# A change to a kernel

A Trainium2 kernel in raw Bass. Each change is traced through the code before it is run; then its result is given, and at the end why.

## The inputs

From the reference program:

~~~python
kernel_name = 'mk_gnn_ffn_d2_gnn_r8_6d3f58'
~~~

The reference program's inputs, by name, type and shape:

~~~text
x: float32 [1250, 512]
src: int32 [41250]
dst: int32 [41250]
edge_attr_512: float32 [41250, 512]
L0_gnn_Wm: float32 [512, 512]
L0_gnn_bm: float32 [512]
L0_gnn_Wu: float32 [512, 1024]
L0_gnn_bu: float32 [512]
L0_gnn_gamma: float32 [512]
L0_gnn_beta: float32 [512]
L0_ffn_router_w: float32 [8, 512]
L0_ffn_w1_all: float32 [8, 256, 512]
L0_ffn_b1_all: float32 [8, 256]
L0_ffn_w2_all: float32 [8, 512, 256]
L0_ffn_b2_all: float32 [8, 512]
L1_gnn_eps: float32 []
L1_gnn_W1: float32 [512, 1024]
L1_gnn_b1: float32 [1024]
L1_gnn_g1: float32 [1024]
L1_gnn_be1: float32 [1024]
L1_gnn_W2: float32 [1024, 512]
L1_gnn_b2: float32 [512]
L1_gnn_g2: float32 [512]
L1_gnn_be2: float32 [512]
L1_ffn_gfc1_w: float32 [512, 512]
L1_ffn_gfc1_b: float32 [512]
L1_ffn_gfc2_w: float32 [8, 512]
L1_ffn_gfc2_b: float32 [8]
L1_ffn_W1: float32 [256, 512]
L1_ffn_b1: float32 [256]
L1_ffn_W2: float32 [512, 256]
L1_ffn_b2: float32 [512]
L1_ffn_ln_g: float32 [512]
L1_ffn_ln_b: float32 [512]
L1_ffn_tv_W1: float32 [8, 256, 512]
L1_ffn_tv_b1: float32 [8, 256]
L1_ffn_tv_W2: float32 [8, 512, 256]
L1_ffn_tv_b2: float32 [8, 512]
L1_ffn_tv_ln_g: float32 [8, 512]
L1_ffn_tv_ln_b: float32 [8, 512]
~~~

## The kernel

This version passes the check below. Parts that the changes do not touch are left out, as marked.

~~~python
from contextlib import ExitStack
import concourse.bass as bass
from concourse import mybir
F32 = mybir.dt.float32
F32R = mybir.dt.float32r
F16 = mybir.dt.float16
BF16 = mybir.dt.bfloat16
I32 = mybir.dt.int32
U32 = mybir.dt.uint32
ALU = mybir.AluOpType
ACT = mybir.ActivationFunctionType
AX = mybir.AxisListType.X
P = 128
NODES, D, EDGES = 1250, 512, 41250
TILES, TP = 10, 125
KT = D // P
GROUP = 4
SLOTS = 3
WIN = 20
BATCHES = -(-EDGES // (GROUP * P))
TABLE = BATCHES + 7
ROWS_IN = BATCHES + SLOTS
NPAD = 1280
SRC_PAD = 1250
QSTEP = 2000
STEPS = 64
VISITS_MAX = (BATCHES * STEPS + 2) // SLOTS
HOT = 32
SIDE = 13
TO_INT = 12582912.0
EXPERTS, FF = 8, 256
HID = 1024
EPS = 1e-5
MERGE = 0.03
COLS = [(0, 417), (417, 417), (834, 416)]
NC3 = len(COLS)
ADDED_LAST = 2
SPANS = [(0, 500), (500, 500), (1000, 250)]
F32R_SAFE = 2048
CONVERT = ("act", "dve", "act", "dve", "act", "dve", "act", "pool", "pool", "pool")
BANKS = 8
VEC = {}
# ... lines 43 to 47 left out
NVEC = _at
# ... lines 49 to 74 left out
def h3_jobs():
    jobs = []
    hidden = [("gate_hidden", o, c) for c in range(NC3) for o in range(KT)]
    for t in range(TILES):
        jobs.append(("h3_T", t))
        if t + BANKS < TILES:
            jobs.append(("gin_T", t + BANKS))
        if hidden and (COLS[hidden[0][2]][0] + COLS[hidden[0][2]][1] - 1) // TP <= t:
            jobs.append(hidden.pop(0))
    return jobs + hidden
def norm_calls():
    calls = [("h0", t) for t in range(TILES)]
    for t in range(TILES):
        calls += [("update", t), ("x1", t)]
    calls += [("x2", t) for t in range(TILES)] + [("up", h) for h in range(8)] + [("down", h) for h in range(KT)]
    calls += [("x3", t) for t in range(TILES)] + [("y", t) for t in range(TILES)]
    return {call: n for n, call in enumerate(calls)}
def gnn_ffn_kernel(nc, a, out, counts):
    job_number = psum_jobs()
    norm_number = norm_calls()
    with ExitStack() as ctx:
        def sb(name, shape, dt=F32):
            return ctx.enter_context(nc.sbuf_tensor(name, shape, dt))
        def sem(name):
            return ctx.enter_context(nc.semaphore(name))
        XR = sb("X", [P, TILES * D])
        H = sb("H", [TP, TILES, D])
        HT = sb("HT", [P, KT, NODES])
        with nc.sbuf_tensor("AT", [P, TILES * NPAD], F32R) as AT:
            pass
        late = sb("late", [P, TILES * NPAD])
        U = sb("U", [P, 8 * NODES])
        W = sb("W", [P, 8192])
        rows = sb("rows", [TP, 3, D])
        with nc.sbuf_tensor("hi", [P, GROUP, D], F32R) as hi, nc.sbuf_tensor("lo", [P, GROUP, D], F32R) as lo:
            pass
        spare = sb("spare", [P, 2 * GROUP * D])
        ident = sb("ident", [P, P])
        vec = sb("vec", [P, NVEC])
        small = sb("small", [P, 208])
        rng = sb("rng", [2, TABLE + 8], I32)
        AT3 = AT[0:TP, :].rearrange("p (s n) -> p s n", s=TILES)
        ATX = late[0:TP, :].rearrange("p (s n) -> p s n", s=TILES)
        def view(region, at, parts, *shape):
            n = 1
            for s in shape:
                n *= s
            v = region[0:parts, at:at + n]
            if len(shape) == 2:
                return v.rearrange("p (a b) -> p a b", a=shape[0])
            return v
        X = view(XR, 0, TP, TILES, D)
        ZT = view(U, 0, P, KT, NPAD)
        UP = KT * NPAD
        def slot_view(region, at, n, s):
            return region[:, at + s * n:at + (s + 1) * n]
        edge_rows = [XR[:, 0:GROUP * D], XR[:, GROUP * D:2 * GROUP * D], spare[:, 0:GROUP * D]]
        src_hot = [slot_view(spare, 2048, 250, s).bitcast(BF16).rearrange("p (j n) -> p j n", j=GROUP) for s in range(SLOTS)]
        key_hot = [slot_view(spare, 2800, 400, s).bitcast(BF16).rearrange("p (j n) -> p j n", j=GROUP) for s in range(SLOTS)]
        dst_hot = [slot_view(XR, 4096, 128, s).rearrange("p (j n) -> p j n", j=GROUP) for s in range(SLOTS)]
        sums = [slot_view(XR, 4480, 128, s) for s in range(SLOTS)]
        keys = [slot_view(XR, 4864, 8, s) for s in range(SLOTS)]
        NT = TABLE * GROUP
        idx = W[:, 6144:6144 + 2 * NT].bitcast(I32)
        quot = view(W, 6848, P, NT)
        dst_f = view(U, UP, P, NT)
        src_f = view(U, UP + 352, P, NT)
        key_all = view(U, UP + 704, P, TABLE, 2 * GROUP)
        src_rem = view(U, UP + 1408, P, NT)
        iota_key = view(U, UP + 1760, P, TILES * WIN)
        iota_src = view(U, UP + 1960, P, TP)
        iota_dst = view(U, UP + 2085, P, HOT)
        step_base = view(U, UP + 2117, P, STEPS)
        b_min = view(U, UP + 2181, P, TABLE)
        b_max = view(U, UP + 2269, P, TABLE)
        base_wide = view(U, UP + 2357, TABLE, P)
        above = view(U, UP + 2485, TABLE, STEPS)
        starts_after = view(U, 7680, BATCHES, BATCHES)
        covers = view(U, 7768, BATCHES, BATCHES)
        joint_w = view(U, UP, P, KT, D)
        joint_b = view(W, 0, TP, D)
        bmB = view(W, 7424, P, KT, P)
        degB = view(W, 6144, P, NODES)
        recB = view(XR, 0, P, NODES)
        hidden = [view(U, s * 2 * NODES, P, 2, NODES) for s in range(2)]
        gateT = view(U, 0, EXPERTS, NODES)
        gate = view(U, UP + 2100, TP, TILES, EXPERTS)
        probs = view(U, UP + 2200, TP, TILES, EXPERTS)
        top_v = view(U, UP + 2300, TP, TILES, EXPERTS)
        top_i = U[0:TP, UP + 2400:UP + 2480].bitcast(U32).rearrange("p (t e) -> p t e", t=TILES)
        top_f = view(U, UP + 2500, TP, TILES, EXPERTS)
        pick = view(U, UP + 2600, TP, TILES, EXPERTS)
        pick2 = view(U, UP + 2700, TP, TILES, EXPERTS)
        iota8 = sb("iota8", [TP, EXPERTS])
        rtmp = view(U, UP + 2810, TP, TILES)
# ... lines 170 to 173 left out
        UT = view(U, 0, P, 8, NODES)
# ... lines 175 to 195 left out
        psum = [ctx.enter_context(nc.psum_tensor(f"psum{b}", [P, 512], F32)) for b in range(BANKS)]
# ... lines 197 to 204 left out
        some = sb("some", [TP, TILES])
        rng_f = sb("rng_f", [2, TABLE])
        zeros = sb("zeros", [P, D], BF16)
        ones_r = sb("ones_r", [P, P], F32R)
        ch_stats = small[:, 16:34]
        ch_mv = small[:, 34:36]
        ch_rstd = small[:, 36:37]
        ch_ve = small[:, 37:38]
        minus_half = small[:, 38:39]
        no_bias = small[:, 39:40]
        gsum = small[:, 40:52]
        ghm = small[:, 52:56]
        gB = small[:, 56:64]
        g9 = small[:, 64:65]
        lnc = small[0:EXPERTS + 1, 65:66]
        b1m = small[:, 66:68]
        pair_b1 = small[:, 74:78]
        eps1 = small[0:TP, 68:69]
        eps_in = small[0:TP, 69:70]
        depth = small[0:1, 12:13]
        over = small[0:1, 13:14].bitcast(I32)
        stat = small[0:TABLE, 70:72]
        visits_f = small[0:1, 72:73]
        ones = small[:, 80:208]
        def Q(t):
            return job_number[t]
        idx_in, x_in, vec_in, wmsg_in, wupd_in, rows_in = (sem(n) for n in (
            "idx_in", "x_in", "vec_in", "wmsg_in", "wupd_in", "rows_in"))
        consts = sem("consts")
        dve, act, pool = sem("dve_step"), sem("act_step"), sem("pool_step")
        tables = sem("tables")
        table_T = sem("table_T")
        rng_ready = sem("rng_ready")
        zeroed = sem("zeroed")
        ones_r_set = sem("ones_r_set")
        h0_ready, h0_T, h0_copied = sem("h0_ready"), sem("h0_T"), sem("h0_copied")
        rows_landed = [sem(f"edge_rows_landed{s}") for s in range(SLOTS)]
        keys_ready = [sem(f"keys_ready{s}") for s in range(SLOTS)]
        hot_ready = [sem(f"hot_ready{s}") for s in range(SLOTS)]
        sums_full = [sem(f"sums_full{s}") for s in range(SLOTS)]
        sums_copied = [sem(f"sums_copied{s}") for s in range(SLOTS)]
        sums_T = [sem(f"sums_T{s}") for s in range(SLOTS)]
        counts_full = [sem(f"counts_full{s}") for s in range(SLOTS)]
        flushed = [sem(f"flushed{s}") for s in range(SLOTS)]
        bank_full = [sem(f"bank_full{b}") for b in range(BANKS)]
        bank_free = [sem(f"bank_free{b}") for b in range(BANKS)]
        landed = {n: sem(f"{n}_landed") for n in (
            "router_w", "moe_b2", "w1", "w2", "tv_w1", "tv_w2", "ffn_small")}
        moe_in = [sem(f"moe_weights_landed{s}") for s in range(2)]
        cover_ready, cover_full = sem("cover_ready"), sem("cover_full")
        counts_done, counts_safe, counts_stored, counts_restored = (sem(n) for n in (
            "counts_done", "counts_safe", "counts_stored", "counts_restored"))
        converted = {n: sem(f"converted_by_{n}") for n in ("act", "dve", "pool")}
        var_ready, inv_std_ready = sem("var_ready"), sem("inv_std_ready")
        mean_ready, bmB_ready = sem("mean_ready"), sem("bmB_ready")
        gelu_in, gelu_done = sem("gelu_in"), sem("gelu_done")
        h1_ready, pair_b1_set = sem("h1_ready"), sem("pair_b1_set")
        logits_in, exp_done, gate_ready = sem("logits_in"), sem("exp_done"), sem("gate_ready")
        xh_done, bias_done = sem("xh_done"), sem("bias_done")
        over_ready = sem("over_ready")
        split_hi, split_lo, split_used = sem("split_hi"), sem("split_lo"), sem("split_used")
        h2_ready, h3_ready = sem("h2_ready"), sem("h3_ready")
        up_norm, up_done = sem("up_norm"), sem("up_done")
        down_norm, down_done = sem("down_norm"), sem("down_done")
        gsum_done, ghm_ready, g_ready = sem("gsum_done"), sem("ghm_ready"), sem("g_ready")
        w1m_ready, w2m_ready, out_ready, stored = (sem(n) for n in (
            "w1m_ready", "w2m_ready", "out_ready", "stored"))
        shift_ready = sem("shift_ready")
        y_scaled, y_ready, last_ready = sem("y_scaled"), sem("y_ready"), sem("last_ready")
        class Place:
            def __init__(self, eng, with_base=False):
                self.eng = eng
                self.batch, self.step, self.steps, self.more = (
                    eng.alloc_register(n) for n in ("batch", "step", "steps", "more"))
                eng.reg_mov(self.batch, 0)
                eng.reg_mov(self.step, 0)
                self.load()
            def at(self):
                return self.eng.snap(self.batch, min_val=0, max_val=ROWS_IN - 1)
            def load(self):
                self.eng.reg_load(self.steps, rng[0:1, bass.ds(self.at(), 1)])
            def advance(self):
                eng = self.eng
                eng.reg_add(self.step, self.step, 1)
                eng.reg_sub(self.more, self.steps, self.step)
                eng.reg_alu(self.more, self.more, 1, ALU.min)
                eng.reg_mul(self.step, self.step, self.more)
                eng.reg_add(self.batch, self.batch, 1)
                eng.reg_sub(self.batch, self.batch, self.more)
                self.load()
        def rounds(eng):
            eng.wait_ge(rng_ready, 1)
            return eng.value_load(rng[0:1, TABLE:TABLE + 1], min_val=BATCHES // SLOTS, max_val=VISITS_MAX)
        def wait_converted(eng, s):
            eng.wait_ge(converted[CONVERT[s]], CONVERT[0:s + 1].count(CONVERT[s]))
        def in_place(s):
            return AT3[:, s, 0:NODES], ATX[:, s, 0:NODES]
        def full(eng, job, loops=0):
            n = Q(job)
            eng.wait_ge(bank_full[n % BANKS], loops + (n // BANKS + 1))
        def emptied(eng, job):
            n = Q(job)
            eng.wait_ge(bank_free[n % BANKS], n // BANKS + 1)
        def spans_under(c, w, spans):
            return [q for q, (c0, w0) in enumerate(spans) if c0 < c + w and c < c0 + w0]
        def bank(job):
            return psum[Q(job) % BANKS]
        def frees(ins, job):
            ins.then_inc(bank_free[Q(job) % BANKS], 1)
        def tile(ap, t):
            return ap[:, :, t * TP:(t + 1) * TP]
        def half_slot(eng, layer, k):
            n = layer * 2 * TILES + k
            if n >= 2 * GROUP:
                eng.wait_ge(split_used, n - 2 * GROUP + 1)
            return n % (2 * GROUP)
        block = ctx.enter_context(nc.Block())
        @block.sync
        def _(sp):
            def load_rows(s, first):
                sp.dma_start(edge_rows[s], a["edge_attr"][bass.ds(first, GROUP * P), :]
                             .rearrange("(p j) d -> p (j d)", j=GROUP)).then_inc(rows_landed[s], 16)
            sp.dma_start(idx, a["edges"]).then_inc(idx_in, 16)
# ... lines 328 to 334 left out
            def one_round(i):
                for s in range(SLOTS):
                    if not (isinstance(i, int) and i == 0 and s == 0):
                        sp.wait_ge(counts_full[s], i + 1)
                        load_rows(s, sp.snap(place.at() * (GROUP * P)))
                    place.advance()
# ... lines 341 to 403 left out
        def _(pl):
            pl.memset(ident[:, :], 0.0).then_inc(pool, 1)
            pl.memset(minus_half, -0.5).then_inc(pool, 1)
            pl.wait_ge(pool, 2)
            pl.affine_select(out=ident[:, :], in_=ident[:, :], compare_op=ALU.not_equal, fill=1.0, base=0,
                             pattern=[[-1, P]], channel_multiplier=1).then_inc(consts, 1)
            pl.iota(step_base, pattern=[[WIN, STEPS]], base=0, channel_multiplier=0,
                    allow_small_or_imprecise_dtypes=True).then_inc(consts, 1)
            pl.iota(iota_src, pattern=[[1, TP]], base=0, channel_multiplier=0,
                    allow_small_or_imprecise_dtypes=True).then_inc(consts, 1)
            pl.iota(iota_key, pattern=[[QSTEP, TILES], [1, WIN]], base=0, channel_multiplier=0,
                    allow_small_or_imprecise_dtypes=True).then_inc(consts, 1)
            pl.iota(iota_dst, pattern=[[1, HOT]], base=0, channel_multiplier=0,
                    allow_small_or_imprecise_dtypes=True).then_inc(consts, 1)
            pl.iota(iota8[:, :], pattern=[[1, EXPERTS]], base=0, channel_multiplier=0,
                    allow_small_or_imprecise_dtypes=True).then_inc(consts, 1)
            pl.memset(U[:, 0:KT * NPAD], 0.0).then_inc(zeroed, 1)
            for s in range(4):
# ... lines 422 to 424 left out
            def inv_std(name, i):
                pl.wait_ge(var_ready, norm_number[name, i] + 1)
                if name in ("up", "down"):
                    o, v = ch_rstd, ch_ve
                else:
                    o, v = ln_rs[:, i:i + 1], ln_ve[:, i:i + 1]
                pl.tensor_tensor(o, v, minus_half[0:v.shape[0], :], ALU.pow).then_inc(inv_std_ready, 1)
            def scale_and_shift(name, t):
                inv_std(name, t)
                pl.wait_ge(inv_std_ready, norm_number[name, t] + 1)
                pl.tensor_tensor(ln_nb[:, t:t + 1], ln_nm[:, t:t + 1], ln_rs[:, t:t + 1], ALU.mult).then_inc(shift_ready, 1)
# ... lines 436 to 446 left out
            pl.wait_ge(pool, 3)
            pl.tensor_scalar(eyeps, ident[0:TP, 0:TP], eps1, None, ALU.mult).then_inc(pool, 1)
            for t in range(TILES):
                scale_and_shift("x2", t)
            for t in range(TILES):
                pl.wait_ge(h2_ready, t + 1)
                pl.tensor_tensor(X[:, t, :], X[:, t, :], H[:, t, :], ALU.add).then_inc(xh_done, 1)
            for name, n_out in (("up", 8), ("down", KT)):
                for h in range(n_out):
                    inv_std(name, h)
            for t in range(TILES):
                scale_and_shift("x3", t)
            emptied(pl, ("rows", 0))
            emptied(pl, ("rows", 2))
            for t in range(TILES):
                pl.wait_ge(h3_ready, t + 1)
                emptied(pl, ("h3_T", t))
                pl.tensor_tensor(H[:, t, :], H[:, t, :], rows[:, 0, :], ALU.add).then_inc(bias_done, 1)
                pl.tensor_tensor(X[:, t, :], X[:, t, :], rows[:, 2, :], ALU.add).then_inc(bias_done, 1)
            for t in range(TILES + 1):
                if t < TILES:
                    inv_std("y", t)
                if 1 <= t <= TILES - ADDED_LAST:
                    pl.wait_ge(y_ready, t)
                    pl.tensor_tensor(X[:, t - 1, :], X[:, t - 1, :], H[:, t - 1, :], ALU.add).then_inc(out_ready, 1)
        @block.scalar
        def _(ac):
            ac.wait_ge(dve, 2)
            nc.scalar.activation(ones_r[:, :], ones, ACT.Copy).then_inc(ones_r_set, 1)
            for s in range(4, TILES):
                nc.scalar.activation(ATX[:, s, :], zeros[0:TP, 0:1].broadcast_to([TP, NPAD]), ACT.Copy).then_inc(zeroed, 1)
            ac.wait_ge(vec_in, 32)
            def normalized(layer, t, src, ready):
                ac.wait_ge(shift_ready, layer * TILES + t + 1)
                nc.scalar.activation(H[:, t, :], src, ACT.Identity, scale=ln_rs[:, t:t + 1],
                                     bias=ln_nb[:, t:t + 1]).then_inc(ready, 1)
            def copy_sums(s, i):
                ac.wait_ge(sums_full[s], i + 1)
                ac.wait_ge(sums_T[s], i + 1)
                nc.scalar.activation(sums[s], psum[s][:, 0:P], ACT.Copy).then_inc(sums_copied[s], 1)
            def split_half(layer, k):
                r, s = divmod(k, TILES)
                at = half_slot(ac, layer, k)
                if layer * 2 * TILES + k >= 2 * GROUP:
                    ac.wait_ge(split_lo, layer * 2 * TILES + k - 2 * GROUP + 1)
                nc.scalar.activation(hi_half[0:TP, at, :], H[:, s, r * 256:(r + 1) * 256], ACT.Copy).then_inc(split_hi, 1)
            n_rounds = rounds(ac)
            for i in range(SIDE):
                for s in range(SLOTS):
                    copy_sums(s, i)
                if 1 <= i <= TILES:
                    normalized(0, i - 1, H[:, i - 1, :], h0_ready)
                if i >= 3:
                    t = i - 3
                    ac.wait_ge(h0_T, t + 1)
                    nc.scalar.activation(tile(HT, t), psum[7][:, 0:KT * TP].rearrange("p (k n) -> p k n", k=KT),
                                         ACT.Copy).then_inc(h0_copied, 1)
            with ac.Fori(SIDE, n_rounds) as i:
                for s in range(SLOTS):
                    copy_sums(s, i)
            ac.wait_ge(counts_safe, 1)
            for s in range(TILES):
                if CONVERT[s] == "act":
                    to, ex = in_place(s)
                    nc.scalar.activation(to, ex, ACT.Copy).then_inc(converted["act"], 1)
            for k in range(2 * GROUP):
                split_half(0, k)
            for k in range(KT):
                job = ("joint_w", k)
                full(ac, job)
                frees(nc.scalar.activation(joint_w[:, k, :], bank(job)[:, :], ACT.Copy), job)
            full(ac, ("joint_b",))
            frees(nc.scalar.activation(joint_b, bank(("joint_b",))[0:TP, :], ACT.Copy), ("joint_b",))
            for q in range(3):
                w = min(4, TILES - 4 * q) * TP
                full(ac, ("deg", q))
                frees(nc.scalar.activation(degB[:, q * 500:q * 500 + w], bank(("deg", q))[:, 0:w], ACT.Copy), ("deg", q))
            for k in range(2 * GROUP, 2 * TILES):
                split_half(0, k)
            for t in range(TILES + 2):
# ... lines 527 to 529 left out
                if t >= 2:
                    job = ("h1_T", t - 2)
                    full(ac, job)
                    frees(nc.scalar.activation(tile(HT, t - 2), bank(job)[:, 0:KT * TP].rearrange("p (k n) -> p k n", k=KT),
                                               ACT.Copy), job)
            emptied(ac, ("router",))
            nc.scalar.activation(probs, probs, ACT.Exp).then_inc(exp_done, 1)
            with ac.Fori(0, EXPERTS // 2) as pair:
                n = Q(("moe_hidden", 1, 1, NC3 - 1))
                ac.wait_ge(bank_free[n % BANKS], pair * 4 + (n // BANKS - 3))
                nc.scalar.activation(pair_b1, vec[:, bass.ds(pair * 4 + VEC["moe_b1"][0], 4)], ACT.Copy)\
                    .then_inc(pair_b1_set, 1)
                ac.wait_ge(pair_b1_set, pair + 1)
# ... lines 543 to 550 left out
            for q in range(3):
                w = min(4, TILES - 4 * q) * TP
                job = ("gate_T", q)
                full(ac, job)
                frees(nc.scalar.activation(gateT[:, q * 500:q * 500 + w], bank(job)[0:EXPERTS, 0:w], ACT.Copy), job)
            for k in range(TILES + 5):
                for t in (0, 1) if k == 0 else (k + 1,):
# ... lines 558 to 562 left out
            for r in range(2):
                for q, (c, w) in enumerate(SPANS):
                    for f in range(2):
                        job = ("gin", r, q, f)
                        full(ac, job)
                        frees(nc.scalar.activation(HT[:, 2 * r + f, c:c + w], bank(job)[:, 0:w], ACT.Copy), job)
                if r == 0:
                    for k in range(TILES + 5, 2 * TILES):
# ... lines 571 to 587 left out
            for job in h3_jobs():
                if job[0] == "h3_T":
# ... lines 590 to 593 left out
                    frees(nc.scalar.activation(tile(HT, job[1]), bank(job)[:, 0:KT * TP].rearrange("p (k n) -> p k n", k=KT),
                                               ACT.Copy), job)
                if job[0] == "gate_hidden":
                    _, o, q = job
# ... lines 598 to 601 left out
            for r in range(3):
                full(ac, ("rows", r))
                frees(nc.scalar.activation(rows[:, r, :], bank(("rows", r))[0:TP, :], ACT.Copy), ("rows", r))
            full(ac, ("b1m",))
            frees(nc.scalar.activation(b1m, bank(("b1m",))[:, 0:2], ACT.Copy), ("b1m",))
            emptied(ac, ("b1m",))
            for m in range(2):
# ... lines 609 to 619 left out
        def _(ve):
# ... lines 621 to 623 left out
            def did(ins):
                steps[0] += 1
                ins.then_inc(dve, 1)
            def settle():
                ve.wait_ge(dve, steps[0])
            def chain(ins):
                did(ins)
                settle()
            def layer_norm_stats(src, t, negated=False):
                chain(nc.vector.bn_stats(ln_st[:, t, :], src))
                chain(nc.vector.bn_aggr(ln_mv[:, t, :], ln_st[:, t, :]))
                if negated:
                    nc.vector.tensor_scalar(ln_nm[:, t:t + 1], ln_mv[:, t, 0:1], -1.0, None, ALU.mult)
                nc.vector.tensor_scalar(ln_ve[:, t:t + 1], ln_mv[:, t, 1:2], EPS, None, ALU.add).then_inc(var_ready, 1)
            def normalize(dst, src, name, t):
                ve.wait_ge(inv_std_ready, norm_number[name, t] + 1)
                return nc.vector.tensor_scalar(dst, src, ln_mv[:, t, 0:1], ln_rs[:, t:t + 1], ALU.subtract, ALU.mult)
# ... lines 641 to 644 left out
            did(nc.vector.memset(lnc[:, :], 1.0 - EXPERTS * MERGE))
            settle()
            did(nc.vector.memset(lnc[0:EXPERTS, :], MERGE))
            def by_batch(v):
                return v.rearrange("p (b j) -> p b j", j=GROUP)
            ve.wait_ge(idx_in, 16)
            did(nc.vector.tensor_copy(dst_f, idx[:, 0:NT]))
            chain(nc.vector.tensor_copy(src_f, idx[:, NT:2 * NT]))
            did(nc.vector.tensor_reduce(b_min, by_batch(dst_f), AX, ALU.min))
            nc.vector.tensor_reduce(b_max, by_batch(dst_f), AX, ALU.max).then_inc(tables, 1)
            chain(nc.vector.tensor_scalar(quot, src_f, 1.0 / TP, 0.5 / TP - 0.5, ALU.mult, ALU.add))
            chain(nc.vector.tensor_scalar(quot, quot, TO_INT, TO_INT, ALU.add, ALU.subtract))
            did(nc.vector.scalar_tensor_tensor(out=src_rem, in0=quot, scalar=-float(TP), in1=src_f,
                                               op0=ALU.mult, op1=ALU.add))
            did(nc.vector.tensor_scalar(key_all[:, :, 0:GROUP], by_batch(quot), float(QSTEP), None, ALU.mult))
            low, high, span = stat[:, 1:2], small[0:TABLE, 73:74], small[0:TABLE, 14:15]
            ve.wait_ge(table_T, 1)
            chain(nc.vector.tensor_reduce(low, psum[0][0:TABLE, 0:P], AX, ALU.min))
            chain(nc.vector.tensor_reduce(high, psum[1][0:TABLE, 0:P], AX, ALU.max))
            nc.vector.tensor_copy(base_wide, low.broadcast_to([TABLE, P])).then_inc(tables, 1)
            chain(nc.vector.tensor_tensor(span, high, low, ALU.subtract))
            ve.wait_ge(consts, 6)
            chain(nc.vector.tensor_scalar(above, step_base[0:TABLE, :], span, None, ALU.is_le))
            nc.vector.tensor_reduce(stat[:, 0:1], above, AX, ALU.add).then_inc(tables, 1)
            ve.wait_ge(table_T, 2)
            chain(nc.vector.tensor_tensor(key_all[:, :, GROUP:2 * GROUP], by_batch(dst_f),
                                          psum[2][:, 0:TABLE].unsqueeze(2).broadcast_to([P, TABLE, GROUP]), ALU.subtract))
            did(nc.vector.tensor_tensor(key_all[:, :, 0:GROUP], key_all[:, :, 0:GROUP], key_all[:, :, GROUP:2 * GROUP], ALU.add))
            ve.wait_ge(table_T, 3)
            did(nc.vector.tensor_copy(rng[:, 0:TABLE], psum[3][0:2, 0:TABLE]))
            chain(nc.vector.tensor_reduce(visits_f, psum[3][0:1, 0:BATCHES], AX, ALU.add))
            chain(nc.vector.tensor_scalar(visits_f, visits_f, 1.0 / SLOTS, 1.0 / SLOTS, ALU.mult, ALU.add))
            chain(nc.vector.tensor_scalar(visits_f, visits_f, TO_INT, TO_INT, ALU.add, ALU.subtract))
            nc.vector.tensor_copy(rng[0:1, TABLE:TABLE + 1], visits_f).then_inc(rng_ready, 1)
            n_rounds = rounds(ve)
            place = Place(ve)
            low_reg = ve.alloc_register("window_low")
            window = [ve.alloc_register(f"window{s}") for s in range(SLOTS)]
            def hots(s, i):
                b = place.at()
                step = ve.snap(place.step, min_val=0, max_val=STEPS - 1)
                ve.wait_ge(counts_full[s], i + 1)
                nc.vector.tensor_scalar(keys[s], key_all[:, bass.ds(b, 1), :].rearrange("p b j -> p (b j)"),
                                        step_base[:, bass.ds(step, 1)], None, ALU.subtract).then_inc(keys_ready[s], 1)
                nc.vector.tensor_tensor(src_hot[s], iota_src.unsqueeze(1).broadcast_to([P, GROUP, TP]),
                                        src_rem[:, bass.ds(b * GROUP, GROUP)].unsqueeze(2).broadcast_to([P, GROUP, TP]),
                                        ALU.is_equal)
                ve.wait_ge(keys_ready[s], i + 1)
                for j in range(GROUP):
                    nc.vector.tensor_scalar(key_hot[s][:, j, :], iota_key, keys[s][:, j:j + 1], None, ALU.is_equal)
                nc.vector.tensor_tensor(dst_hot[s], iota_dst.unsqueeze(1).broadcast_to([P, GROUP, HOT]),
                                        keys[s][:, GROUP:2 * GROUP].unsqueeze(2).broadcast_to([P, GROUP, HOT]),
                                        ALU.is_equal).then_inc(hot_ready[s], 1)
                ve.reg_load(low_reg, rng[1:2, bass.ds(b, 1)])
                ve.reg_mul(window[s], place.step, WIN)
                ve.reg_add(window[s], window[s], low_reg)
                place.advance()
            def flush(s, i):
                at = ve.snap(window[s], min_val=0, max_val=NODES - 1)
                ve.wait_ge(flushed[s - 1], i + 1 + (s > 0))
                ve.wait_ge(counts_full[s], i + 2)
                into = ATX[:, :, bass.ds(at, WIN)]
                nc.vector.tensor_tensor(into, psum[SLOTS + s][0:TP, 0:TILES * WIN].rearrange("p (q w) -> p q w", q=TILES), into, ALU.add)
                ve.wait_ge(sums_T[s], i + 2)
                into = ZT[:, :, bass.ds(at, WIN)]
                nc.vector.tensor_tensor(into, psum[s][:, P:2 * P].rearrange("p (k w) -> p k w", k=KT)[:, :, 0:WIN], into,
                                        ALU.add).then_inc(flushed[s], 1)
            def one_round(i):
                for s in range(SLOTS):
                    hots((s + 1) % SLOTS, i if s < SLOTS - 1 else i + 1)
                    flush(s, i)
            hots(0, 0)
            lows = psum[2][0:BATCHES, 0:BATCHES]
            chain(nc.vector.tensor_scalar(starts_after, lows, stat[0:BATCHES, 1:2], None, ALU.is_ge))
            nc.vector.scalar_tensor_tensor(out=covers, in0=lows, scalar=high[0:BATCHES, :], in1=starts_after,
                                           op0=ALU.is_le, op1=ALU.mult).then_inc(cover_ready, 1)
            ve.wait_ge(zeroed, TILES + 1)
            for i in range(SIDE):
                one_round(i)
                if i == 0:
                    ve.wait_ge(x_in, 16 * TILES)
                if i == 2:
                    ve.wait_ge(cover_full, 1)
                    chain(nc.vector.tensor_reduce(depth, psum[6][0:1, 0:BATCHES], AX, ALU.max))
                    chain(nc.vector.tensor_scalar(depth, depth, float(F32R_SAFE // (GROUP * P)), None, ALU.is_gt))
                    nc.vector.tensor_copy(over, depth).then_inc(over_ready, 1)
                if i < TILES:
                    layer_norm_stats(H[:, i, :], i, negated=True)
            with ve.Fori(SIDE, n_rounds) as i:
                one_round(i)
            for s in range(SLOTS):
                ve.wait_ge(flushed[s], n_rounds + 1)
            ve.sem_inc(counts_done, 1)
            bm = vec[:, VEC["bm"][0]:VEC["bm"][1]]
            ve.wait_ge(vec_in, 32)
            nc.vector.tensor_copy(bmB, bm.unsqueeze(2).broadcast_to([P, KT, P])).then_inc(bmB_ready, 1)
            ve.wait_ge(counts_safe, 1)
            for s in range(TILES):
                if CONVERT[s] == "dve":
                    to, ex = in_place(s)
                    nc.vector.tensor_copy(to, ex).then_inc(converted["dve"], 1)
            def split_half(layer, k):
                r, s = divmod(k, TILES)
                at = half_slot(ve, layer, k)
                ve.wait_ge(split_hi, layer * 2 * TILES + k + 1)
                nc.vector.tensor_tensor(lo_half[0:TP, at, :], H[:, s, r * 256:(r + 1) * 256],
                                        hi_half[0:TP, at, :].bitcast(F32), ALU.subtract).then_inc(split_lo, 1)
# ... lines 752 to 802 left out
            def per_node(v):
                return v.unsqueeze(2).broadcast_to([TP, TILES, EXPERTS])
            chain(nc.vector.tensor_reduce(rtmp, logits, AX, ALU.max))
            frees(nc.vector.tensor_tensor(probs, logits, per_node(rtmp), ALU.subtract), ("router",))
            ve.wait_ge(exp_done, 1)
            chain(nc.vector.tensor_reduce(rsum, probs, AX, ALU.add))
            chain(nc.vector.reciprocal(rsum, rsum))
            chain(nc.vector.tensor_tensor(probs, probs, per_node(rsum), ALU.mult))
# ... lines 811 to 837 left out
            for t in range(TILES + 1):
                if t < TILES:
# ... lines 840 to 842 left out
                    emptied(ve, job)
                    layer_norm_stats(X[:, t, :], t, negated=True)
                if t >= 2:
                    split_half(1, t - 2)
# ... lines 847 to 863 left out
            for t in range(TILES):
# ... lines 865 to 868 left out
                emptied(ve, job)
                layer_norm_stats(X[:, t, :], t, negated=True)
            for o in range(KT):
                for q in range(NC3):
                    emptied(ve, ("gate_hidden", o, q))
            chain(nc.vector.tensor_reduce(ghm, gsum.rearrange("p (o q) -> p o q", o=KT), AX, ALU.add))
            chain(nc.vector.tensor_scalar(ghm, ghm, 1.0 / NODES, None, ALU.mult))
            nc.vector.tensor_copy(ghmB, ghm.unsqueeze(2).broadcast_to([P, KT, P])).then_inc(ghm_ready, 1)
# ... lines 877 to 884 left out
            def hidden_half(v, m):
                return v.rearrange("p (k f) -> p k f", k=KT)[:, :, m * P:(m + 1) * P]
# ... lines 887 to 899 left out
            def residual(t):
                job = ("ffn_out", t)
                full(ve, job)
                ve.wait_ge(bias_done, 2 * t + 2)
                frees(nc.vector.tensor_tensor(H[:, t, :], bank(job)[0:TP, :], H[:, t, :], ALU.add), job)
# ... lines 905 to 913 left out
                nc.vector.tensor_scalar(ln_ve[:, t:t + 1], ln_mv[:, t, 1:2], EPS, None, ALU.add).then_inc(var_ready, 1)
                nc.vector.scalar_tensor_tensor(out=h, in0=h, scalar=ln_mv[:, t, 0:1], in1=rows[:, 1, :],
                                               op0=ALU.subtract, op1=ALU.mult).then_inc(y_scaled, 1)
            for t in range(TILES - ADDED_LAST, TILES):
                ve.wait_ge(y_ready, t + 1)
                nc.vector.tensor_tensor(X[:, t, :], X[:, t, :], H[:, t, :], ALU.add).then_inc(last_ready, 1)
        @block.tensor
        def _(pe):
            for s in range(SLOTS):
                pe.sem_inc(counts_full[s], 1)
                pe.sem_inc(sums_T[s], 1)
            def take(job, loops=0):
                n = Q(job)
                if n >= BANKS:
                    pe.wait_ge(bank_free[n % BANKS], loops + n // BANKS)
                return psum[n % BANKS]
            def fills(ins, job):
                ins.then_inc(bank_full[Q(job) % BANKS], 1)
            def product(job, out_ap, pairs, loops=0):
                take(job, loops)
                for i, (l, r) in enumerate(pairs):
                    mm = nc.tensor.matmul(out_ap, l, r, start=(i == 0), stop=(i == len(pairs) - 1))
                fills(mm, job)
            pe.wait_ge(consts, 1)
            pe.wait_ge(tables, 1)
            nc.tensor.transpose(psum[0][0:TABLE, 0:P], b_min, ident[:, :])
            nc.tensor.transpose(psum[1][0:TABLE, 0:P], b_max, ident[:, :]).then_inc(table_T, 1)
            pe.wait_ge(tables, 2)
            nc.tensor.matmul(psum[2][:, 0:TABLE], base_wide, ident[0:TABLE, 0:TABLE], start=True, stop=True).then_inc(table_T, 1)
            pe.wait_ge(tables, 3)
            nc.tensor.transpose(psum[3][0:2, 0:TABLE], stat, ident[0:TABLE, 0:TABLE]).then_inc(table_T, 1)
            def visit(s, i):
                pe.wait_ge(rows_landed[s], i * 16 + 16)
                pe.wait_ge(hot_ready[s], i + 1)
                pe.wait_ge(flushed[s], i + 1)
                for j in range(GROUP):
                    for f in range(KT):
                        mm = nc.tensor.matmul(psum[s][HOT * f:HOT * (f + 1), 0:P], dst_hot[s][:, j, :],
                                              edge_rows[s][:, j * D + f * P:j * D + (f + 1) * P], start=(j == 0),
                                              stop=(j == GROUP - 1), tile_position=(0, HOT * f))
                mm.then_inc(sums_full[s], 1)
                for j in range(GROUP):
                    mm = nc.tensor.matmul(psum[SLOTS + s][0:TP, 0:TILES * WIN], src_hot[s][:, j, :], key_hot[s][:, j, :],
                                          start=(j == 0), stop=(j == GROUP - 1))
                mm.then_inc(counts_full[s], 1)
                pe.wait_ge(sums_copied[s], i + 1)
                nc.tensor.transpose(psum[s][:, P:2 * P], sums[s], ident[:, :]).then_inc(sums_T[s], 1)
            n_rounds = rounds(pe)
            for i in range(SIDE):
                for s in range(SLOTS):
                    visit(s, i)
                if i == 1:
                    pe.wait_ge(cover_ready, 1)
                    nc.tensor.matmul(psum[6][0:1, 0:BATCHES], ones[0:BATCHES, 0:1], covers, start=True,
                                     stop=True).then_inc(cover_full, 1)
                if 2 <= i <= TILES + 1:
                    t = i - 2
                    pe.wait_ge(h0_ready, t + 1)
                    if t >= 1:
                        pe.wait_ge(h0_copied, t)
                    for f in range(KT):
                        mm = nc.tensor.transpose(psum[7][:, f * TP:(f + 1) * TP], H[:, t, f * P:(f + 1) * P],
                                                 ident[0:TP, 0:TP])
                    mm.then_inc(h0_T, 1)
            with pe.Fori(SIDE, n_rounds) as i:
                for s in range(SLOTS):
                    visit(s, i)
            pe.wait_ge(counts_done, 1)
            pe.wait_ge(h0_copied, TILES)
            pe.wait_ge(wmsg_in, 16)
            pe.wait_ge(wupd_in, 16)
            for i in range(KT):
                job = ("joint_w", i)
                product(job, bank(job)[:, :], [(w_msg[:, k, i * P:(i + 1) * P], w_upd[:, KT + k, :]) for k in range(KT)])
            pe.wait_ge(bmB_ready, 1)
            job = ("joint_b",)
            product(job, bank(job)[0:TP, :], [(bmB[:, k, 0:TP], w_upd[:, KT + k, :]) for k in range(KT)])
            pe.wait_ge(over_ready, 1)
            over_reg = pe.alloc_register("over")
            pe.reg_load(over_reg, over)
            pe.wait_ge(ones_r_set, 1)
            def degrees(left, right):
                for q, (c, w) in enumerate(SPANS):
                    job = ("deg", q)
                    product(job, bank(job)[:, 0:w], [(left[0:TP, :], right[:, s, c:c + w]) for s in range(TILES)])
            def counts_product(name, layer, r):
                many = pe.snap(over_reg, min_val=0, max_val=1)
                with pe.If(many == 0):
# ... lines 1002 to 1005 left out
                    for s in range(TILES):
                        n = (layer * 2 + r) * TILES + s
                        for part, ready in ((hi_half, split_hi), (lo_half, split_lo)):
                            pe.wait_ge(ready, n + 1)
                            for f in range(2):
                                for q, (c, w) in enumerate(SPANS):
                                    job = (name, r, q, f)
                                    opens = s == 0 and part is hi_half
                                    b = take(job) if opens else bank(job)
                                    mm = nc.tensor.matmul(b[:, 0:w], part[0:TP, n % (2 * GROUP), f * P:(f + 1) * P],
                                                          AT3[:, s, c:c + w], start=opens, stop=False, skip_group_check=True)
                        mm.then_inc(split_used, 1)
                with pe.If(many > 0):
                    pe.sem_inc(split_used, TILES)
# ... lines 1020 to 1024 left out
                    for q, (c, w) in enumerate(SPANS):
                        for f in range(2):
                            job = (name, r, q, f)
                            b = take(job)
                            for s in range(TILES):
                                nc.tensor.matmul(b[:, 0:w], H[:, s, (2 * r + f) * P:(2 * r + f + 1) * P],
                                                 ATX[:, s, c:c + w], start=(s == 0), stop=False, skip_group_check=True)
            for r in range(2):
                counts_product("agg_in", 0, r)
                for q, (c, w) in enumerate(SPANS):
                    for f in range(2):
                        job = ("agg_in", r, q, f)
                        fills(nc.tensor.matmul(bank(job)[:, 0:1], zeros[:, 0:P], zeros[:, 0:1], start=False, stop=True,
                                               skip_group_check=True), job)
                if r == 0:
                    job = ("deg_T",)
# ... lines 1041 to 1043 left out
                    for t in range(TILES):
                        mm = nc.tensor.matmul(b[0:TP, t:t + 1], degB[0:1, t * TP:(t + 1) * TP], ones[0:1, 0:1], start=True, stop=True)
                    fills(mm, job)
            for i in range(KT):
                emptied(pe, ("joint_w", i))
            emptied(pe, ("joint_b",))
            def transposed(job, t):
                b = take(job)
                for f in range(KT):
                    mm = nc.tensor.transpose(b[:, f * TP:(f + 1) * TP], H[:, t, f * P:(f + 1) * P], ident[0:TP, 0:TP])
                fills(mm, job)
            def route(t):
                emptied(pe, ("h1_T", t))
                for k in range(KT):
                    mm = nc.tensor.matmul(bank(("router",))[0:TP, t * EXPERTS:(t + 1) * EXPERTS],
                                          HT[:, k, t * TP:(t + 1) * TP], router_w[:, k, :], start=(k == 0), stop=(k == KT - 1))
                return mm
            for t in range(TILES + 2):
                if t < TILES:
# ... lines 1063 to 1097 left out
            for q in range(3):
                job = ("gate_T", q)
                b = take(job)
                for i in range(min(4, TILES - 4 * q)):
                    mm = nc.tensor.transpose(b[0:EXPERTS, i * TP:(i + 1) * TP], gate[:, 4 * q + i, :], ident[0:TP, 0:TP])
                fills(mm, job)
            pe.wait_ge(landed["moe_b2"], 16)
            for q in range(3):
# ... lines 1106 to 1109 left out
            for r in range(2):
# ... lines 1111 to 1113 left out
                for q, (c, w) in enumerate(SPANS):
                    for f in range(2):
                        job = ("gin", r, q, f)
                        for i in range(w // TP):
                            t = c // TP + i
                            mm = nc.tensor.matmul(bank(job)[:, i * TP:(i + 1) * TP], H[:, t, (2 * r + f) * P:(2 * r + f + 1) * P],
                                                  eyeps, start=False, stop=(i == w // TP - 1), skip_group_check=True)
                        fills(mm, job)
            pe.wait_ge(landed["w1"], 16)
            for h in range(8):
# ... lines 1124 to 1134 left out
            for ks in (range(7), range(7, 8)):
                pe.wait_ge(up_done, ks[-1] + 1)
                for job in early:
# ... lines 1138 to 1140 left out
                    for k in ks:
                        mm = nc.tensor.matmul(b[:, 0:w], w2[:, k, o * P:(o + 1) * P], UT[:, k, c:c + w],
                                              start=(k == 0), stop=(k == 7), skip_group_check=True)
                    if ks[-1] == 7:
                        fills(mm, job)
            for o in range(2, KT):
                for q, (c, w) in enumerate(COLS):
# ... lines 1148 to 1150 left out
            def down_T(t, fs):
                for f in fs:
                    mm = nc.tensor.transpose(bank(("gin_T", t))[0:TP, f * P:(f + 1) * P], HT[:, f, t * TP:(t + 1) * TP],
                                             ident[:, :])
                return mm
            pe.wait_ge(down_done, KT - 1)
            for t in range(BANKS):
# ... lines 1158 to 1182 left out
            for k in range(KT):
                nc.tensor.matmul(b[:, 0:EXPERTS], ghmB[:, k, :], gfc2[:, k, :], start=(k == 0), stop=False)
            nc.tensor.matmul(b[:, 0:EXPERTS], ones[0:1, :], gfc2_b, start=False, stop=True)
            for k in range(KT):
                nc.tensor.matmul(b[0:EXPERTS, EXPERTS:EXPERTS + 1], gfc2[:, k, :], ghm[:, k:k + 1], start=(k == 0), stop=False)
            fills(nc.tensor.matmul(b[0:EXPERTS, EXPERTS:EXPERTS + 1], gfc2_b, ones[0:1, 0:1], start=False, stop=True), job)
            pe.wait_ge(g_ready, 1)
            for r in range(3):
# ... lines 1191 to 1194 left out
            for m in range(2):
                mm = nc.tensor.matmul(b[:, m:m + 1], tv_rows[:, m * P:(m + 1) * P], g9[0:EXPERTS + 1, :], start=True, stop=True)
            fills(mm, job)
            fw1 = ffn_w1.rearrange("p (k f) -> p k f", k=KT)
            fw2 = ffn_w2.rearrange("p (k n) -> p k n", k=2)
# ... lines 1200 to 1213 left out
def kernel(**inputs):
# ... lines 1215 to 1218 left out
    def kxm(w):
        return np.ascontiguousarray(w.reshape(-1, P, w.shape[1]).transpose(1, 0, 2))
    def by_partition(i, fill):
        last = np.broadcast_to(fill, (TABLE * GROUP * P - EDGES,)).astype(np.int32)
        return np.concatenate([i, last]).reshape(TABLE, P, GROUP).transpose(1, 0, 2).reshape(P, -1)
    def cols(v):
        return v.reshape(-1, P).T
# ... lines 1226 to 1249 left out
    aps = {n: nc.dram_tensor(f"in_{n}", v.shape, mybir.dt.from_np(v.dtype), kind="ExternalInput").ap()
           for n, v in f.items()}
    out = nc.dram_tensor("out", (NODES, D), F32, kind="ExternalOutput").ap()
    counts = nc.dram_tensor("counts", (TP, TILES * NPAD), F32, kind="Internal").ap()
# ... lines 1254 to 1257 left out
~~~

## The check

Each version is built for the chip and then run in the instruction-level simulator with its race detector on. The run must end, and the outputs must be finite and agree with the reference within bounds. A version can fail by a data race, a semaphore race, a deadlock, NaN or inf, wrong values, a read of memory that it has not written, or a refusal by the build. The simulator fills memory that was never written with NaN and refuses most reads of bytes that still belong to an earlier tile.

## Change 1, to the kernel above

~~~diff
--- before.py
+++ after.py
@@ -132,7 +132,8 @@
         src_hot = [slot_view(spare, 2048, 250, s).bitcast(BF16).rearrange("p (j n) -> p j n", j=GROUP) for s in range(SLOTS)]
         key_hot = [slot_view(spare, 2800, 400, s).bitcast(BF16).rearrange("p (j n) -> p j n", j=GROUP) for s in range(SLOTS)]
         dst_hot = [slot_view(XR, 4096, 128, s).rearrange("p (j n) -> p j n", j=GROUP) for s in range(SLOTS)]
-        sums = [slot_view(XR, 4480, 128, s) for s in range(SLOTS)]
+        sums = [slot_view(U, 8000, D, s) for s in range(SLOTS)]
+        fold = XR[:, 4960:4960 + HOT]
         keys = [slot_view(XR, 4864, 8, s) for s in range(SLOTS)]
         NT = TABLE * GROUP
         idx = W[:, 6144:6144 + 2 * NT].bitcast(I32)
@@ -236,6 +237,7 @@
         table_T = sem("table_T")
         rng_ready = sem("rng_ready")
         zeroed = sem("zeroed")
+        fold_ready = sem("fold_ready")
         ones_r_set = sem("ones_r_set")
         h0_ready, h0_T, h0_copied = sem("h0_ready"), sem("h0_T"), sem("h0_copied")
         rows_landed = [sem(f"edge_rows_landed{s}") for s in range(SLOTS)]
@@ -483,7 +485,7 @@
             def copy_sums(s, i):
                 ac.wait_ge(sums_full[s], i + 1)
                 ac.wait_ge(sums_T[s], i + 1)
-                nc.scalar.activation(sums[s], psum[s][:, 0:P], ACT.Copy).then_inc(sums_copied[s], 1)
+                nc.scalar.activation(sums[s], psum[s][:, :], ACT.Copy).then_inc(sums_copied[s], 1)
             def split_half(layer, k):
                 r, s = divmod(k, TILES)
                 at = half_slot(ac, layer, k)
@@ -676,6 +678,7 @@
             chain(nc.vector.tensor_scalar(visits_f, visits_f, 1.0 / SLOTS, 1.0 / SLOTS, ALU.mult, ALU.add))
             chain(nc.vector.tensor_scalar(visits_f, visits_f, TO_INT, TO_INT, ALU.add, ALU.subtract))
             nc.vector.tensor_copy(rng[0:1, TABLE:TABLE + 1], visits_f).then_inc(rng_ready, 1)
+            nc.vector.tensor_reduce(fold, ident[:, :].rearrange("p (j w) -> p w j", j=GROUP), AX, ALU.add).then_inc(fold_ready, 1)
             n_rounds = rounds(ve)
             place = Place(ve)
             low_reg = ve.alloc_register("window_low")
@@ -707,7 +710,7 @@
                 nc.vector.tensor_tensor(into, psum[SLOTS + s][0:TP, 0:TILES * WIN].rearrange("p (q w) -> p q w", q=TILES), into, ALU.add)
                 ve.wait_ge(sums_T[s], i + 2)
                 into = ZT[:, :, bass.ds(at, WIN)]
-                nc.vector.tensor_tensor(into, psum[s][:, P:2 * P].rearrange("p (k w) -> p k w", k=KT)[:, :, 0:WIN], into,
+                nc.vector.tensor_tensor(into, psum[SLOTS + s][:, 2 * P:3 * P].rearrange("p (k w) -> p k w", k=KT)[:, :, 0:WIN], into,
                                         ALU.add).then_inc(flushed[s], 1)
             def one_round(i):
                 for s in range(SLOTS):
@@ -945,20 +948,22 @@
             def visit(s, i):
                 pe.wait_ge(rows_landed[s], i * 16 + 16)
                 pe.wait_ge(hot_ready[s], i + 1)
+                for j in range(GROUP):
+                    mm = nc.tensor.matmul(psum[s][HOT * j:HOT * (j + 1), :], dst_hot[s][:, j, :], edge_rows[s][:, j * D:(j + 1) * D],
+                                          start=True, stop=True, tile_position=(0, HOT * j))
+                mm.then_inc(sums_full[s], 1)
                 pe.wait_ge(flushed[s], i + 1)
-                for j in range(GROUP):
-                    for f in range(KT):
-                        mm = nc.tensor.matmul(psum[s][HOT * f:HOT * (f + 1), 0:P], dst_hot[s][:, j, :],
-                                              edge_rows[s][:, j * D + f * P:j * D + (f + 1) * P], start=(j == 0),
-                                              stop=(j == GROUP - 1), tile_position=(0, HOT * f))
-                mm.then_inc(sums_full[s], 1)
                 for j in range(GROUP):
                     mm = nc.tensor.matmul(psum[SLOTS + s][0:TP, 0:TILES * WIN], src_hot[s][:, j, :], key_hot[s][:, j, :],
                                           start=(j == 0), stop=(j == GROUP - 1))
                 mm.then_inc(counts_full[s], 1)
                 pe.wait_ge(sums_copied[s], i + 1)
-                nc.tensor.transpose(psum[s][:, P:2 * P], sums[s], ident[:, :]).then_inc(sums_T[s], 1)
+                for f in range(KT):
+                    mm = nc.tensor.matmul(psum[SLOTS + s][:, 2 * P + f * HOT:2 * P + (f + 1) * HOT], sums[s][:, f * P:(f + 1) * P],
+                                          fold, start=True, stop=True)
+                mm.then_inc(sums_T[s], 1)
             n_rounds = rounds(pe)
+            pe.wait_ge(fold_ready, 1)
             for i in range(SIDE):
                 for s in range(SLOTS):
                     visit(s, i)
~~~

### Trace

1. The diff, in order.
 - `sums` moves from XR 4480 (128 columns per slot) to U 8000 with D = 512 columns per slot. `fold` is new, at XR 4960..4992.
 - Semaphore `fold_ready` is new.
 - `copy_sums` (ScalarE) copies all 512 columns of `psum[s]`.
 - VectorE builds `fold` from `ident` and increments `fold_ready`.
 - The ZT half of `flush` reads `psum[SLOTS + s]` columns 256..384 instead of `psum[s]` 128..256.
 - `visit` (TensorE): four matmuls, each 32 partitions x 512 columns, go into `psum[s]` ahead of the `flushed` wait. The transpose becomes four matmuls against `fold` into `psum[SLOTS + s]` columns 256..384.
 - TensorE waits `fold_ready` once before its loop.

2. Placement of `sums`. BATCHES = ceil(41250/512) = 81, TABLE = 88, NT = 352, UP = 5120. Printed views of U used around the loop: ZT 0..5120, dst_f to 5472, src_f to 5824, key_all to 6528, src_rem to 6880, the iotas and step_base to 7301, b_min and b_max to 7477, base_wide to 7605, above to 7669, starts_after 7680..7761, covers 7768..7849. The new slots are 8000..8512, 8512..9024 and 9024..9536, inside 10000 columns. The zeroing memset stops at 5120. Later views such as `joint_w` (5120..7168) come after `counts_done`. Some view definitions are left out, so only printed ones used around the loop are compared; none overlaps.

3. Placement and contents of `fold`. XR has 5120 columns; keys occupy 4864..4888 and dst_hot 4096..4480, so 4960..4992 is free during the loop. `ident[:, :].rearrange("p (j w) -> p w j", j=GROUP)` is [128, 32, 4]; reducing the last axis gives fold[p, w] = 1 exactly when p % 32 == w. Is `ident` written by then? VectorE has passed `ve.wait_ge(consts, 6)`, and the six Pool instructions that increment `consts` include the affine_select. TensorE reads `fold` only after `pe.wait_ge(fold_ready, 1)`. Both ends are closed.

4. Arithmetic. For group j, `psum[s][32j:32j+32, :]` = dst_hot_j^T @ edge_rows_j, with K = 128, M = 32, N = 512 fp32, exactly one 2 KiB bank. Each has start=True and sits in its own quadrant; clearing acts per bank and quadrant, as the Trainium skill's PSUM page says, so no group disturbs another. The fold product for f is out[d, w] = sum over j of sums[32j+w, 128f+d], placed at column 256 + 32f + w. The flush view "p (k w) -> p k w" therefore receives the same [d, k, w] as the old transpose gave. Values are right, and all 128 partitions are written before the copy.

5. Moving the sums matmuls above `pe.wait_ge(flushed[s], i + 1)`: is `psum[s]` free? Its only loop reader is now the ScalarE copy, and visit(s, i-1) already passed `pe.wait_ge(sums_copied[s], i)`. For i = 0, psum[0] and psum[1] held table transposes, read before rng_ready; hots(0,0) comes later on VectorE. psum[2] is read by `starts_after` and `covers`, after hots(0,0), but visit(2,0) waits hot_ready[2] >= 1, which comes from hots(2,0) inside one_round(0), after both reads in VectorE's FIFO. visit(1,0) is likewise behind hots(1,0). Closed by the hot_ready wait.

6. Reuse of inputs. load_rows and hots(s, i) wait counts_full[s] >= i+1; that increment is on the last counts matmul, behind the sums matmuls, and matmuls complete in program order. Overwriting sums[s] is guarded by `ac.wait_ge(sums_T[s], i + 1)`: initial 1 plus i completed fold groups. Both hold at i = 0, i = 6 (values 7) and the dynamic rounds.

7. The next question is whether `psum[SLOTS + s]` survives two products. Counts occupy columns 0..200, fold products 256..384, so the bytes are disjoint. The counts group has ended before the first fold start=True clears the bank's bits; data stays. No numeric damage from the bits.

8. Who else touches that bank while the fold products are written? Take s = 0, i = 0, banks psum[0] and psum[3]. TensorE: sums matmuls, sums_full[0] = 1; `flushed[0]` >= 1; four counts matmuls into psum[3], counts_full[0] = 2 (with the initial 1); `pe.wait_ge(sums_copied[s], i + 1)`; four fold matmuls into psum[3]; sums_T[0] = 2. VectorE in flush(0, 0): `ve.wait_ge(counts_full[s], i + 2)` passes at 2, then it reads `psum[SLOTS + s][0:TP, 0:TILES * WIN]`, bank 3, partitions 0..124. Only after this read does it wait `sums_T[s]` >= 2.

9. Does anything order that read with the fold matmuls? TensorE's one intervening wait is sums_copied[0] >= 1, set by ScalarE. copy_sums waits sums_full[0] and sums_T[0] >= 1, neither coming from this VectorE read. The flushed[0] increment that follows the read is awaited only in visit(0, 1), after the fold matmuls. In the other direction, VectorE's first read needs counts_full only. So neither precedes the other. In the earlier code the transpose wrote psum[s], and this read was of psum[3+s], different banks.

10. Middle and last trips. At s = 1, i = 6: the read passes with counts_full[1] = 8, while folds into psum[4] wait only sums_copied[1] = 7. The `Fori` rounds repeat the pattern, for s = 2 in psum[5] too. Overlap in time is plausible: the 512-column copy begins at sums_full, the counts matmuls run beside it, and the folds follow near the moment the VectorE read of 200 columns begins. The PSUM page warns that TensorE writing and VectorE reading one bank and quadrant at once raise a collision even at disjoint columns, with wrong reads; a semaphore has to separate them by bank. Partitions 0..124 touch all four quadrants, as the folds do.

11. The second flush read, columns 256..384, is after sums_T, so it is ordered with the folds, and the next counts matmuls wait flushed[s]. No deadlock cycle arises: the sums matmuls wait on less than before, and fold_ready is incremented before VectorE enters its loop.

12. Forecast. Layout, arithmetic, fold setup and semaphore counts hold on the printed lines. The fault met first, already in round 0, is the unordered pair in psum[3 + s]: fold matmul writes against the counts read in `flush`. It is a PSUM bank conflict between TensorE and VectorE. The remaining doubt is whether the detector counts same-bank, disjoint-column accesses, or only overlap in simulated time.

Verdict before the run: it fails with a data race (chance of passing: 10 in 100).

### Result

The version failed with a data race.

~~~text
PsumBankConflict: PSUM bank conflict (core 0): DVE READ(psum3) and the earlier PE WRITE(psum3) both use PSUM bank 3, partitions 0-31, and nothing orders them: the earlier instruction is PE instruction #16 and engine DVE is only synchronized with PE instructions through #12.
Prior Instruction I-6607 :  PE Matmult out=[dt.float32@psum3_set+352:[[512, 128], [1, 32]]] in=[dt.float32@X_set+4960:[[5120, 128], [1, 32]], dt.float32@U_set+8384:[[10000, 128], [1, 128]]] start_tensor_calc=True stop_tensor_calc=True tile_size=(128, 128) tile_position=(0, 0)  update:S[sums_T0]++1
Current Instruction I-2351 : DVE TensorTensor out=[dt.float32@late_set:R[DVE_tmp_2354][[12800, 125], [1280, 10], [1, 20]]] in=[dt.float32@psum3_set:[[512, 125], [1, 200]], dt.float32@late_set:R[DVE_tmp_2354][[12800, 125], [1280, 10], [1, 20]]] op=AluOpType.add 
~~~

## Trying a fix

Step 9 found it: the fold matmul into `psum3` (columns 256 plus 32f; the message shows +352) and the `flush` read of columns 0 to 200 share bank 3. VectorE is synchronized only through PE #12, not #16. The fold products must wait for that read, in every slot.

~~~diff
--- before.py
+++ after.py
@@ -248,4 +248,5 @@
         sums_T = [sem(f"sums_T{s}") for s in range(SLOTS)]
         counts_full = [sem(f"counts_full{s}") for s in range(SLOTS)]
+        counts_read = [sem(f"counts_read{s}") for s in range(SLOTS)]
         flushed = [sem(f"flushed{s}") for s in range(SLOTS)]
         bank_full = [sem(f"bank_full{b}") for b in range(BANKS)]
@@ -708,5 +709,6 @@
                 ve.wait_ge(counts_full[s], i + 2)
                 into = ATX[:, :, bass.ds(at, WIN)]
-                nc.vector.tensor_tensor(into, psum[SLOTS + s][0:TP, 0:TILES * WIN].rearrange("p (q w) -> p q w", q=TILES), into, ALU.add)
+                nc.vector.tensor_tensor(into, psum[SLOTS + s][0:TP, 0:TILES * WIN].rearrange("p (q w) -> p q w", q=TILES), into,
+                                        ALU.add).then_inc(counts_read[s], 1)
                 ve.wait_ge(sums_T[s], i + 2)
                 into = ZT[:, :, bass.ds(at, WIN)]
@@ -959,4 +961,5 @@
                 mm.then_inc(counts_full[s], 1)
                 pe.wait_ge(sums_copied[s], i + 1)
+                pe.wait_ge(counts_read[s], i + 1)
                 for f in range(KT):
                     mm = nc.tensor.matmul(psum[SLOTS + s][:, 2 * P + f * HOT:2 * P + (f + 1) * HOT], sums[s][:, f * P:(f + 1) * P],
~~~

Each `flush(s, i)` raises `counts_read[s]` to i + 1 when its counts read completes, and the folds of `visit(s, i)` wait for it. That read needs only this visit's `counts_full` and earlier flushes; `hots` ahead of it needs earlier counts, so no cycle appears. The `flushed` wait still separates the second read from the next counts. The three added semaphores should fit. Left-out U views and a hidden second fault remain the main risks. Chance of passing: 85 in 100.

The patched version passed the check.

The run confirms that waiting on `counts_read[s]` orders the pair in all slots and brings no deadlock; the patched version was not run on a chip. It cures the fault. The folds give up their overlap with the counts read. The forecast's "That read needs only this visit's `counts_full` and earlier flushes" is too narrow: `ve.wait_ge(zeroed, TILES + 1)`, `x_in` and `cover_full` also stand ahead of such reads.

## Why change 1 failed

The deciding rule is in the Trainium skill's PSUM page: engines must be ordered per bank and quadrant, not per address. Before the change the transpose wrote `psum[s]`, a different bank from the counts, so `ve.wait_ge(sums_T[s], i + 2)` below the counts read was harmless. In the simulated run the fold came first, but on a chip an overlap would raise `PSUM_COLLISION`, with wrong reads likely (not run).

The trace in hindsight. The forecast was right. Steps 8 and 9 decided it.

One false step, 9: the increment "is awaited only in visit(0, 1)". VectorE awaits it as well: flush(1, 0) has `ve.wait_ge(flushed[s-1], i + 1 + (s > 0))`, which is `flushed[0]` >= 2. TensorE's first such wait is still visit(0, 1), so the finding stands. Step 9 also says that VectorE's first read "needs counts_full only"; a `flushed[s-1]` wait stands before it too, but it orders nothing against the folds of this visit.

Step 8 takes `flushed[0]` >= 1 as met; the initial increment is not in the printed lines.

The failing run settles step 12's doubt: disjoint columns of one bank count, and what the message reports is a missing order, not an overlap in simulated time. The patched version adds that order and passes.

To carry over. When a matmul result moves into a PSUM bank that another engine already reads or writes, check each of that engine's accesses to the bank in the quadrants of the new write, disjoint columns included, for a wait on the new write's semaphore or for a wait that holds the write back.
